# A change to a kernel

A Trainium2 kernel in raw Bass. Each change is traced through the code before it is run; then its result is given, and at the end why.

## The inputs

The reference program's inputs, by name, type and shape:

~~~text
x: float32 [4096, 128]
adj: float32 [4096, 4096]
L0_gnn_W1: float32 [128, 128]
L0_gnn_b1: float32 [128]
L0_gnn_W2: float32 [128, 128]
L0_gnn_b2: float32 [128]
L1_gnn_ff0_w: float32 [2, 128, 128]
L1_gnn_ff1_w: float32 [2, 128, 128]
L1_gnn_attn_w: float32 [2, 256]
L1_gnn_g1: float32 [128]
L1_gnn_b1: float32 [128]
L1_gnn_g2: float32 [128]
L1_gnn_b2: float32 [128]
~~~

## The kernel

This version passes the check below. Parts that the changes do not touch are left out, as marked.

~~~python
import math
from contextlib import ExitStack
import concourse.bass as bass
from concourse import mybir
F32 = mybir.dt.float32
BF16 = mybir.dt.bfloat16
U8 = mybir.dt.uint8
I32 = mybir.dt.int32
ALU = mybir.AluOpType
ACT = mybir.ActivationFunctionType
AX_X = mybir.AxisListType.X
P = 128
GW = 512
BPG = GW // P
WIDE = 1024
JB = 2
RING = 4
SLOPE = 0.01
WINDOW = 48.0
LN_EPS = 1e-5
# ... lines 21 to 30 left out
def at_turn(count):
    if isinstance(count, Count):
        assert count.start >= 0, count.start
        return count.turn * count.step + count.start
    return count
def bcast(column, n):
    return column.unsqueeze(2).broadcast_to([column.shape[0], column.shape[1], n])
def build(nc, t, out):
    N, C = t["adj"].shape[0], t["W1"].shape[0]
    K = (t["weights"].shape[1] - C - 6) // (3 * C + 2)
    B = N // P
# ... lines 42 to 45 left out
    G = N // WIDE
    GB = WIDE // P
    NC = B // JB
# ... lines 49 to 54 left out
    with ctx:
        block_scope = ctx
        def sb(name, shape, dtype, scope=None):
            return (scope or block_scope).enter_context(nc.sbuf_tensor(name, shape, dtype))
        def sem(name):
            return block_scope.enter_context(nc.semaphore(name))
        W = sb("W", [P, 4, B, C], F32)
# ... lines 62 to 68 left out
        Z0, X1, Z1, ACC = range(4)
# ... lines 70 to 75 left out
        mixed = sb("mixed", [P, K, 2 * C + 1], F32)
# ... lines 77 to 81 left out
        half = sb("half", [P, B], F32)
# ... lines 83 to 97 left out
        early_st = sb("early_st", [P, GB], F32)
        early_rows = sb("early_rows", [GB, P], F32)
# ... lines 100 to 114 left out
        factor = sb("factor", [P, B], F32)
        capped = sb("capped", [P, GB], F32)
        log_part = sb("log_part", [P, GB], F32)
        has_sum = sb("has_sum", [P, GB], F32)
        drop = sb("drop", [P, GB], F32)
        fdrop = sb("fdrop", [P, GB], F32)
        inv = sb("inv", [P, GB], F32)
        sumsq = sb("sumsq", [P, GB], F32)
        rs = sb("rs", [P, GB], F32)
        fin_bn = sb("fin_bn", [P, GB, 6], F32)
        fin_mv = sb("fin_mv", [P, GB, 2], F32)
        fin_scale = sb("fin_scale", [P, GB], F32)
        fin_shift = sb("fin_shift", [P, GB], F32)
# ... lines 128 to 133 stand in the diff
        colacc = xT0
        raw_sums = xT0
        dinv_row = W[:, X1, :, :].rearrange("p b c -> p (b c)")
        rowbuf = W[:, Z1:ACC + 1, :, :].rearrange("p u b c -> p u (b c)")
        first = ExitStack()
# ... lines 139 to 155 left out
        A = sb("A", [P, B, 2 * C + 1], F32)
        numS = sb("numS", [P, WIDE], F32)
        mix = sb("mix", [P, GB, 2, C], F32)
        squares = sb("squares", [P, GB, C], F32)
        final = sb("final", [P, GB, C], F32)
        ps = ctx.enter_context(nc.psum_tensor("ps", [P, 8, GW], F32))
        def sems(names):
            return [sem(name) for name in names.split()]
        x_loaded = [sem(f"x_loaded{k}") for k in range(XP)]
        first_loaded, consts, skip_loaded, ident_ready, zeros_ready, skip_step, skip_ready = sems(
            "first_loaded consts skip_loaded ident_ready zeros_ready skip_step skip_ready")
        row_loaded = sems("row_loaded0 row_loaded1")
        half_loaded = sems("half_loaded0 half_loaded1")
        col_loaded = [sem(f"col_loaded{s}") for s in range(RING)]
        mask_stored = sems("mask_stored0 mask_stored1")
        mask_loaded = [sem(f"mask_loaded{s}") for s in range(TS)]
        xw_done, xw_ready, rowsum_done, deg_step, deg_ready, root_ready = sems(
            "xw_done xw_ready rowsum_done deg_step deg_ready root_ready")
        stat_ready, diag_ready, dinv_ready, pe_block, agg_done, h_summed, hT_ready, hw_done, g_ready, g_copied, mask_made, tile_step = sems(
            "stat_ready diag_ready dinv_ready pe_block agg_done h_summed hT_ready hw_done g_ready g_copied mask_made tile_step")
        own_ready, colown_done, colacc_done, colrow_ready, colpart_step = sems(
            "own_ready colown_done colacc_done colrow_ready colpart_step")
        weights_done, weights_read, gain_mix_ready, mix_step, products_ready, consts_ready, centred = sems(
            "weights_done weights_read gain_mix_ready mix_step products_ready consts_ready centred")
        raw_ready, tr_done, rows_ready, stats_ready, moments_ready, scale_ready, r2_ready, pool_step = sems(
            "raw_ready tr_done rows_ready stats_ready moments_ready scale_ready r2_ready pool_step")
        x1_ready, st_done, st_step, st_ready, s_turned, s_copied, s_stored = sems(
            "x1_ready st_done st_step st_ready s_turned s_copied s_stored")
        z_moved, early_step, early_ready, early_turned, early_copied, early_stored = sems(
            "z_moved early_step early_ready early_turned early_copied early_stored")
        span_turned, top_step, top_done = sems("span_turned top_step top_done")
        mix_turned, mixT_ready, mix_done, mix_ready, z_done, z_read = sems(
            "mix_turned mixT_ready mix_done mix_ready z_done z_read")
        span_step, span_ready, npass_step, npass_ready = sems("span_step span_ready npass_step npass_ready")
        gref_step, below_ready, inside_step, exp_ready, weigh_step, yw_ready = sems(
            "gref_step below_ready inside_step exp_ready weigh_step yw_ready")
        row_in, row_capped, row_ready, relu_made, t_made, chunk_done = sems(
            "row_in row_capped row_ready relu_made t_made chunk_done")
        ref_step, drop_ready, factor_ready, kept = sems("ref_step drop_ready factor_ready kept")
        num_copied, fold_done, fold_read, inv_ready, att_made, squared, rs_step, rs_ready = sems(
            "num_copied fold_done fold_read inv_ready att_made squared rs_step rs_ready")
        y_scaled, y_ready, exp_y_ready, part_summed, sum_ready = sems(
            "y_scaled y_ready exp_y_ready part_summed sum_ready")
# ... lines 199 to 206 stand in the diff
        def block_of(tensor, b):
            return tensor[:, bass.ds(b, 1), :].rearrange("p o n -> p (o n)")
        def row_of(tensor, g):
            return tensor[:, bass.ds(g * GW, GW)]
        def bank(g):
# ... lines 212 to 214 left out
        def group(k):
            return slice(k * BPG, (k + 1) * BPG)
        def cols(k, n=P):
            return slice(k * n, (k + 1) * n)
# ... lines 219 to 235 left out
        PHASE = NC
# ... lines 237 to 246 left out
        def blocks_of(k, part=None):
            lo = k * GB + (0 if part is None else part * BPG)
            return slice(lo, lo + (GB if part is None else BPG))
        def half_of(part):
            return slice(part * BPG, (part + 1) * BPG)
        def mixed_half(part, which):
            return mix[:, half_of(part), bass.ds(which, 1), :].rearrange("p b o c -> p b (o c)")
# ... lines 254 to 259 stand in the diff
        block = ctx.enter_context(nc.Block())
        @block.sync
        def _(sp):
            for k in range(XP):
                sp.dma_start(xT0[:, cols(k, N // XP)], t["xT"][:, cols(k, N // XP)]).then_inc(x_loaded[k], 16)
            for b in range(B):
                u = b % RING
                sp.wait_ge(rowsum_done, b + 1)
                for lo, hi in row_parts(b):
                    sp.dma_start(rowbuf[:, b % 2, lo:hi], adj_rows[b, :, lo:hi])\
                        .then_inc((row_loaded if hi == N else half_loaded)[b % 2], 16)
                sp.wait_ge(pe_block, b + 1)
                if b >= RING:
                    sp.wait_ge(colacc_done, b - RING + 1)
                sp.dma_start(colbuf[:, u, :], adj_cols[b, :, :]).then_inc(col_loaded[u], 16)
                if b == WEIGHTS_AT:
                    sp.dma_start(weights[:, 0:t["weights"].shape[1]], t["weights"]).then_inc(consts, 16)
            sp.wait_ge(colacc_done, B - 2)
            for u in range(AHEAD):
                sp.wait_ge(rowsum_done, B + ROW_CREDIT)
                sp.dma_start(rowbuf[:, u, :], dram_block(adj_cols, u)).then_inc(row_loaded[u], 16)
            sp.wait_ge(colrow_ready, B - 1)
            sp.dma_start(raw_sums, t["xT"]).then_inc(skip_loaded, 16)
            def reload(u, b, turn):
                sp.wait_ge(pe_block, turn + (1 + MASK_CREDIT))
                sp.wait_ge(mask_made, turn + (1 + MASK_CREDIT))
                sp.dma_start(colbuf[:, u, :], dram_block(adj_cols, b)).then_inc(col_loaded[u], 16)
            for u in range(RING):
                reload(u, AHEAD + u, u)
            for n in range(AHEAD):
                sp.wait_ge(pe_block, RING + n + (1 + MASK_CREDIT))
                sp.wait_ge(mask_made, RING + n + (1 + MASK_CREDIT))
                sp.dma_start(late(n)[0], dram_block(adj_cols, late(n)[1])).then_inc(row_loaded[n], 16)
            with sp.Fori(1, ROUNDS) as i:
# ... lines 294 to 297 left out
            def source_row(h, g):
                sp.dma_start(Rrow[:, g % 2, :], s_dram[bass.ds(h, 1), cols(g, WIDE)].rearrange("o n -> (o n)").partition_broadcast(P))\
                    .then_inc(row_in, 16)
            def store(f, k):
                sp.wait_ge(out_ready, at_turn(f + 1))
                sp.dma_start(out_v[:, blocks_of(k), :], final[:, :, :]).then_inc(stored, 16)
            def phase(q, g, next_h, f):
                for c in range(NC):
                    sp.wait_ge(t_made, at_turn(q * (G * NC) + (g * NC + c + 1)))
                    sp.dma_start(mring[:, c % TS, :, :],
                                 mask_dram[cols(c, JB), :, cols(g, WIDE)].rearrange("b p n -> p b n"))\
                        .then_inc(mask_loaded[c % TS], 16)
                    if c == 6:
                        if isinstance(q, int) and g == 0:
                            sp.wait_ge(s_stored, 16)
                        else:
                            sp.wait_ge(relu_made, at_turn(q * (G * NC) + g * NC))
                        source_row(next_h, (g + 1) % G)
                    if c == NC - 1 and f is not None:
                        store(f, (g - 2) % G)
            for n in range(LATE):
                turn = B - LATE + n
                sp.wait_ge(mask_made, turn + (1 + MASK_CREDIT))
                sp.dma_start(dram_block(mask_dram, late(n)[1]), mtile[:, turn % SN, :]).then_inc(mask_stored[turn % SN], 16)
            sp.wait_ge(early_stored, 16)
            source_row(0, 0)
            sp.wait_ge(agg_done, 2 * NG)
            for s in range(SN):
                sp.wait_ge(mask_stored[s], 16 * (B // SN) + STORE_CREDIT)
            sp.sem_inc(stored, 16)
            n = None
            for g in range(G):
                if g == G - 1:
                    more = more_passes(sp)
                phase(0, g, 0 if g < G - 1 else (more == 0), None)
            with sp.Fori(0, more * 2 + 1) as turn:
                q = Count(turn, 1, 1)
                for g in range(G):
# ... lines 336 to 345 stand in the diff
            pool.memset(ident[:, :], 0.0).then_inc(ident_ready, 1)
            pool.memset(half[:, :], -0.5).then_inc(ident_ready, 1)
            pool.wait_ge(ident_ready, 2)
            pool.affine_select(out=ident[:, :], in_=ident[:, :], compare_op=ALU.not_equal, fill=1.0, base=0,
                               pattern=[[-1, P]], channel_multiplier=1).then_inc(ident_ready, 1)
# ... lines 351 to 355 left out
            pool.memset(mixed[:, :, 2 * C:2 * C + 1], 1.0 / C).then_inc(consts_ready, 1)
            def spread_scale(b):
                pool.wait_ge(diag_ready, b + 1)
                pool.partition_all_reduce(dinv_row[:, cols(b)], diag[:, b % RING, :], P, bass.bass_isa.ReduceOp.add)\
                    .then_inc(dinv_ready, 1)
            for b in range(1, B):
# ... lines 362 to 364 left out
                pool.partition_all_reduce(colrow[:, b % 2, :], colacc[:, cols(b)], P, bass.bass_isa.ReduceOp.add)\
# ... lines 366 to 381 left out
            for k in range(NG):
                own = raw_sums[:, cols(k, GW)]
                pool.tensor_scalar(own, own, b2_col, None, ALU.add).then_inc(skip_step, 1)
                pool.wait_ge(skip_step, k + 1)
                pool.tensor_tensor(own, own, dinv_row[:, cols(k, GW)], ALU.mult).then_inc(skip_ready, 1)
# ... lines 387 to 391 left out
            def scale_rows(k):
                pool.wait_ge(moments_ready, k + 1)
                pstep(pool.tensor_tensor(rstd[:, group(k)], mv[:, group(k), 1], eps_all[:, group(k)], ALU.add))
                pool.tensor_tensor(rstd[:, group(k)], rstd[:, group(k)], half[:, group(k)], ALU.pow).then_inc(scale_ready, 1)
            def scale_again(k, n):
                pool.wait_ge(scale_ready, k + n)
                own = slice(k * BPG, (k + n) * BPG)
                r = r2[:, own]
                pstep(pool.tensor_tensor(r, rstd[:, own], rstd[:, own], ALU.mult))
                pstep(pool.tensor_tensor(r, r, mv[:, own, 1], ALU.mult))
                pstep(pool.tensor_scalar(r, r, LN_EPS, 1.0, ALU.add, ALU.mult))
                pool.tensor_tensor(r, r, half[:, own], ALU.pow).then_inc(r2_ready, n)
# ... lines 404 to 409 left out
            def row_scale(m, part):
                u = m * 2 + part
                pool.wait_ge(squared, at_turn(u + 1))
                pool.sem_inc(pool_gate, 1)
                pool.tensor_scalar(rs[:, half_of(part)], sumsq[:, half_of(part)], 1.0 / C, LN_EPS, ALU.mult, ALU.add)\
                    .then_inc(rs_step, 1)
                pool.wait_ge(rs_step, at_turn(u + 1))
                pool.tensor_tensor(rs[:, half_of(part)], rs[:, half_of(part)], half[:, 0:BPG], ALU.pow).then_inc(rs_ready, 1)
            def final_scale(f):
                pool.wait_ge(fin_moments, at_turn(f + 1))
                pool.sem_inc(pool_gate, 1)
                pool.tensor_scalar(fin_scale[:, :], fin_mv[:, :, 1], LN_EPS, 1.0, ALU.add, ALU.mult).then_inc(fin_step, 1)
                pool.wait_ge(fin_step, at_turn(f + 1))
                pool.tensor_tensor(fin_scale[:, :], fin_scale[:, :], half[:, 0:GB], ALU.pow).then_inc(fin_scaled, 1)
            for g in range(1, G):
                for part in range(2):
                    row_scale(g - 1, part)
            more = more_passes(pool)
            with pool.Fori(0, more * 2 + 1) as turn:
                q = Count(turn, 1, 1)
                for g in range(G):
                    final_scale(q * G + (g - G))
# ... lines 432 to 446 stand in the diff
            act.wait_ge(zeros_ready, 3)
            act.activation(small[:, 10:11], small[:, 9:10], ACT.Sqrt)
            for s in range(SN):
                act.sem_inc(mask_stored[s], STORE_CREDIT)
# ... lines 451 to 453 left out
            for b in range(B):
                parts = row_parts(b)
                for part, (lo, hi) in enumerate(parts):
# ... lines 457 to 466 left out
            for head in range(K):
                at = (1 - head) * C
                act.activation(mixed[:, head, at:at + C], ps[:, 0, cols(head)], ACT.Copy).then_inc(weights_read, 1)
# ... lines 470 to 477 left out
            for turn, (u, b) in enumerate(FIRST_TURNS):
# ... lines 479 to 484 left out
            act.activation(small[:, 11:12], small[:, 8:9], ACT.Exp)
# ... lines 486 to 495 left out
            act.activation(early_rows[:, :], ps[0:GB, 1, 0:P], ACT.Copy).then_inc(early_copied, 1)
# ... lines 497 to 503 left out
            for head in range(K):
                at = head * C
                act.activation(mixed[:, head, at:at + C], ps[:, 1, cols(K + head)], ACT.Copy).then_inc(mix_ready, 1)
# ... lines 507 to 511 left out
            act.dma_start(s_dram.rearrange("k (b p) -> (k b) p", p=P)[GB:K * B, :], s_rows[GB:K * B, :]).then_inc(s_stored, 16)
            def turn_weights(q):
                if not isinstance(q, int):
                    act.wait_ge(relu_made, at_turn(q * (G * NC)))
                act.wait_ge(below_ready, at_turn(q + 1))
                act.activation(ratio[:, :], below[:, :], ACT.Exp, scale=1.0 - SLOPE)
                act.activation(weight[:, :], below[:, :], ACT.Exp, scale=SLOPE).then_inc(exp_ready, 1)
                act.wait_ge(exp_ready, at_turn(q + 1))
            def exp_row(ph, slot):
                act.wait_ge(row_capped, at_turn(ph + 1))
                act.activation(Rrow[:, slot, :], Rrow[:, slot, :], ACT.Exp, scale=1.0 - SLOPE).then_inc(row_ready, 1)
            def relus(q, g, c):
# ... lines 524 to 527 left out
                for j in range(JB):
                    last = act.activation(T[:, c % TS, j, :], Rrow[:, g % 2, :], ACT.Relu,
                                          scale=ratio[:, c * JB + j:c * JB + j + 1], bias=small[:, 8:9])
                last.then_inc(relu_made, 1)
            def exp_factor(q, g):
                act.wait_ge(drop_ready, at_turn(q * G + (g - G + 1)))
                act.activation(factor[:, blocks_of(g)], drop[:, :], ACT.Exp).then_inc(factor_ready, 1)
            def copy_sums(m, k):
                act.wait_ge(chunk_done, at_turn(m * NC + (NC + TS)))
                if not (isinstance(m, int) and m == 0):
                    act.wait_ge(fold_done, at_turn(m * 2))
                lo = (k % 2) * 2
                act.activation(numS[:, :], ps[:, lo:lo + 2, :].rearrange("p a n -> p (a n)"), ACT.Copy).then_inc(num_copied, 2)
            def copy_half(q, part):
                m = q * G + (G - 1)
                if part == 0:
                    act.wait_ge(half_done, at_turn(q + 1))
                    act.wait_ge(fold_done, at_turn(m * 2))
                else:
                    act.wait_ge(chunk_done, at_turn(m * NC + (NC + TS)))
                    act.sem_inc(act_gate, 1)
                act.activation(numS[:, cols(part, GW)], ps[:, (G - 1) % 2 * 2 + part, :], ACT.Copy).then_inc(num_copied, 1)
            def square(m, h, part):
                u = m * 2 + part
                act.wait_ge(att_made, at_turn(u + 1))
                act.sem_inc(act_gate, 1)
                for i in range(part * BPG, (part + 1) * BPG):
                    last = act.activation(squares[:, i, :], mix[:, i, bass.ds(1 - h, 1), :].rearrange("p o c -> p (o c)"),
                                          ACT.Square, accum_out=sumsq[:, i:i + 1])
                last.then_inc(squared, 1)
            def scale_y(m, h, part):
                u = m * 2 + part
                act.wait_ge(rs_ready, at_turn(u + 1))
                act.sem_inc(act_gate, 1)
                for i in range(part * BPG, (part + 1) * BPG):
                    last = act.activation(mix[:, i, bass.ds(1 - h, 1), :].rearrange("p o c -> p (o c)"),
                                          mix[:, i, bass.ds(h, 1), :].rearrange("p o c -> p (o c)"),
                                          ACT.Copy, scale=rs[:, i:i + 1])
                last.then_inc(y_scaled, 1)
            def exp_y(m, h, part):
                u = m * 2 + part
                act.wait_ge(y_ready, at_turn(u + 1))
                act.sem_inc(act_gate, 1)
                act.activation(mixed_half(part, h), mixed_half(part, 1 - h), ACT.Exp, scale=float(K),
                               bias=exp_shift[:, :]).then_inc(exp_y_ready, 1)
            def final_rows(f, k, dst, part):
                if part == 0:
                    act.wait_ge(fin_shifted, at_turn(f + 1))
                    act.wait_ge(stored, at_turn(f * 16 + 16))
                    act.sem_inc(act_gate, 1)
                for i in range(part * BPG, (part + 1) * BPG):
                    last = act.activation(final[:, i, :], W[:, bass.ds(dst, 1), k * GB + i, :].rearrange("p o c -> p (o c)"),
                                          ACT.Identity, scale=fin_scale[:, i:i + 1], bias=fin_shift[:, i:i + 1])
                if part == 1:
                    last.then_inc(out_ready, 1)
            def ending(s, m, h, k, finish, last_pass):
# ... lines 584 to 591 left out
                if s in (14, 18):
                    exp_y(m, h, (s - 14) // 4)
                if s in (25, 26) and finish:
                    final_rows(m - 2, k, ACC - 3 * h, s - 25)
            turn_weights(0)
            exp_row(0, 0)
            for g in range(G):
                for c in range(NC):
# ... lines 600 to 606 stand in the diff
                            ending(c + PHASE * (back - 1), g - back, 0, g - back, False, None)
            copy_half(0, 0)
            more = more_passes(act)
            with act.Fori(0, more * 2 + 1) as turn:
                q = Count(turn, 1, 1)
                turn_weights(q)
                for g in range(G):
                    for c in range(NC):
# ... lines 615 to 621 stand in the diff
                            ending(c + PHASE * (back - 1), q * G + (g - back), h, (g - back) % G, True, q - 1)
# ... lines 623 to 642 stand in the diff
            v.sem_inc(mask_made, MASK_CREDIT)
            v.sem_inc(t_made, TS)
            v.memset(zeros[:, :], 0.0).then_inc(zeros_ready, 1)
            v.memset(small[:, 8:9], -1.0).then_inc(zeros_ready, 1)
            v.memset(small[:, 9:10], 1.0).then_inc(zeros_ready, 1)
            v.memset(exp_shift[:, :], 1.0 - LOG_K).then_inc(zeros_ready, 1)
            v.wait_ge(ident_ready, 4)
            DS = 7
            for b in range(B):
# ... lines 652 to 655 left out
                else:
                    before, own, rest = (b - 1) % RING, cols(b), slice((b + 1) * P, N)
                    if b == 1:
                        v.tensor_copy(colacc[:, own], colbuf[:, before, own]).then_inc(colown_done, 1)
                    else:
                        v.wait_ge(colacc_done, b - 1)
                        v.tensor_tensor(colacc[:, own], colacc[:, own], colbuf[:, before, own], ALU.add).then_inc(colown_done, 1)
# ... lines 663 to 686 left out
                v.reciprocal(small[:, 4:5], small[:, 3:4]).then_inc(deg_step, 1)
# ... lines 688 to 700 left out
                own = colbuf[:, u, cols(b)]
# ... lines 702 to 715 left out
            def add_first_bias(k):
                v.wait_ge(agg_done, k + 1)
                v.wait_ge(dinv_ready, (k + 1) * BPG)
# ... lines 719 to 740 left out
            for head in range(K):
                at = (1 - head) * C
                v.tensor_reduce(row_mean[:, head:head + 1], mixed[:, head, at:at + C], AX_X, ALU.add).then_inc(mix_step, 1)
# ... lines 744 to 750 left out
            def add_self(block, b):
                own = block[:, bass.ds(b * P, P)]
                v.tensor_tensor(own, own, ident[:, :], ALU.add).then_inc(own_ready, 1)
            def make_mask(turn, block, b, tile, stored):
                v.wait_ge(mask_stored[tile], stored)
                v.tensor_scalar(mtile[:, tile, :], block, 0.0, None, ALU.is_gt).then_inc(tile_step, 1)
                v.wait_ge(tile_step, turn + 1)
                own = mtile[:, tile, bass.ds(b * P, P)]
                v.tensor_tensor(own, own, ident_u8[:, :], ALU.max).then_inc(mask_made, 1)
# ... lines 760 to 789 left out
            def add_features(k):
                v.wait_ge(agg_done, NG + k + 1)
                v.wait_ge(skip_ready, k + 1)
                own = raw_sums[:, cols(k, GW)]
                v.tensor_tensor(own, ps[:, k, :], own, ALU.add).then_inc(raw_ready, 1)
# ... lines 795 to 812 left out
            for k in range(NG - 1):
# ... lines 814 to 818 left out
                if k == EARLY - 3:
# ... lines 820 to 822 left out
                    v.tensor_tensor(early_st[:, :], ps[:, 0, 0:2 * K * GB].rearrange("p (b m) -> p m b", m=2 * K)[:, 0, :],
                                    rstd[:, 0:GB], ALU.mult).then_inc(early_step, 1)
                    v.wait_ge(early_step, 1)
                    v.tensor_tensor(early_st[:, :], early_st[:, :], r2[:, 0:GB], ALU.mult).then_inc(early_step, 1)
# ... lines 827 to 873 left out
            def weigh(q, c):
                if not isinstance(q, int):
                    v.wait_ge(chunk_done, at_turn(q * (G * NC) + (c + 1 + TS - NC)))
# ... lines 877 to 880 left out
            def mask(q, g, c):
                at = q * (G * NC) + (g * NC + c)
                v.wait_ge(mask_loaded[c % TS], at_turn(q * (G * NC // TS * 16) + (g * (NC // TS) + c // TS + 1) * 16))
# ... lines 884 to 904 left out
            def reference(q, h, new_head, g, s):
                at = q * (G * 4) + (g * 4 + 2 * G - 4 * G)
                own = ref[:, blocks_of(g)]
# ... lines 908 to 930 left out
            def take_sums(m, k, part, first_pass, bank=4):
                u = m * 2 + part
                v.wait_ge(fold_done, at_turn(u + 1))
                blocks = blocks_of(k, part)
                if first_pass:
                    v.tensor_copy(A[:, blocks, :], ps[:, 4:4 + BPG, 0:2 * C + 1]).then_inc(fold_read, 1)
                else:
                    if part == 0:
                        v.wait_ge(factor_ready, at_turn(m - (G - 2)))
                        v.wait_ge(kept, at_turn(m - (G - 2)))
                    for i, b in enumerate(range(k * GB + part * BPG, k * GB + (part + 1) * BPG)):
                        last = v.scalar_tensor_tensor(out=A[:, b, :], in0=ps[:, bank + i, 0:2 * C + 1], scalar=factor[:, b:b + 1],
                                                      in1=A[:, b, :], op0=ALU.mult, op1=ALU.add)
                    last.then_inc(fold_read, 1)
            def mix_rows(m, h, k, part):
                u = m * 2 + part
                v.wait_ge(fold_read, at_turn(u + 1))
                v.reciprocal(inv[:, half_of(part)], A[:, blocks_of(k, part), 2 * C]).then_inc(inv_ready, 1)
                v.wait_ge(inv_ready, at_turn(u + 1))
                v.sem_inc(dve_gate, 1)
# ... lines 951 to 956 left out
            def add_bias(m, h, part):
                u = m * 2 + part
                v.wait_ge(y_scaled, at_turn(u + 1))
                v.sem_inc(dve_gate, 1)
                y = mixed_half(part, 1 - h)
                v.tensor_tensor(y, y, head_slice(y_bias, h).unsqueeze(1).broadcast_to([P, BPG, C]), ALU.add).then_inc(y_ready, 1)
            def elu(m, h, k, part, stage):
                u = m * 2 + part
                blocks = blocks_of(k, part)
                total = plane(ACC - 3 * h, blocks)
                if stage == 0:
                    v.wait_ge(y_ready, at_turn(u + 1))
                    v.sem_inc(dve_gate, 1)
                    v.scalar_tensor_tensor(out=total, in0=mixed_half(part, 1 - h), scalar=-1.0 / K,
                                           in1=plane(X1 + 2 * h, blocks), op0=ALU.max, op1=ALU.add).then_inc(part_summed, 1)
                else:
                    v.wait_ge(exp_y_ready, at_turn(u + 1))
                    v.wait_ge(part_summed, at_turn(u + 1))
                    v.sem_inc(dve_gate, 1)
                    v.scalar_tensor_tensor(out=total, in0=mixed_half(part, h), scalar=1.0 / K,
                                           in1=total, op0=ALU.min, op1=ALU.add).then_inc(sum_ready, 1)
            def final_stats(m, h, k, part):
                f = m - 2
                v.wait_ge(sum_ready, at_turn(m * 2 + part + 1))
                v.sem_inc(dve_gate, 1)
                for i in range(part * BPG, (part + 1) * BPG):
                    last = v.bn_stats(fin_bn[:, i, :], W[:, bass.ds(ACC - 3 * h, 1), k * GB + i, :].rearrange("p o c -> p (o c)"))
                last.then_inc(fin_stats, 1)
            def final_moments(f):
                v.wait_ge(fin_stats, at_turn(f * 2 + 2))
                v.sem_inc(dve_gate, 1)
# ... lines 988 to 1027 left out
            for r in range(Z_FIRST, Z_FIRST + Z_MOVED):
                v.wait_ge(z_done, r + 1)
                for i in range(2):
                    b = 2 * r + i
                    last = v.tensor_scalar(W[:, Z0:Z1 + 1:2, b, :],
                                           ps[:, 2 + r % Z_BANKS, cols(i, 2 * C)].rearrange("p (h c) -> p h c", h=K),
                                           rstd[:, b:b + 1], None, ALU.mult)
                last.then_inc(z_moved, 1)
            for g in range(G):
                if g == G - 1:
                    more = more_passes(v)
                for c in range(NC):
                    mask(0, g, c)
                    if g == 0:
                        if c + 1 < NC:
# ... lines 1043 to 1057 left out
                    if g == 2 and c == 5:
                        v.memset(A[:, blocks_of(G - 1), :], 0.0).then_inc(kept, 1)
                        v.memset(factor[:, blocks_of(G - 1)], 1.0).then_inc(factor_ready, 1)
# ... lines 1061 to 1063 left out
                    if g == G - 1:
                        if c == 9:
                            v.tensor_copy(gref[:, CUR:CUR + 1], gref[:, bass.ds(more == 0, 1)]).then_inc(gref_step, 1)
                        if c == 10:
                            v.wait_ge(gref_step, 3)
# ... lines 1069 to 1075 stand in the diff
            with v.Fori(0, more * 2 + 1) as turn:
                q = Count(turn, 1, 1)
                weigh_weights(q)
                weigh(q, 0)
                for g in range(G):
                    for c in range(NC):
                        mask(q, g, c)
                        if g == 0 and c + 1 < NC:
# ... lines 1084 to 1088 left out
                        if g == G - 1:
                            if c == 9:
                                v.tensor_copy(gref[:, CUR:CUR + 1], gref[:, bass.ds(turn + 1 == more, 1)]).then_inc(gref_step, 1)
                            if c == 10:
                                v.wait_ge(gref_step, at_turn(q * 2 + 3))
# ... lines 1094 to 1160 stand in the diff
                return pe.matmul(*args, skip_group_check=True, **kw)
            def zero_banks(start, stop, k):
                return multiply(ps[:, k, :], zeros[:, 0:P], zeros[:, :], start=start, stop=stop)
            def aggregate(u, blocks):
                for k in range(NG):
                    last = multiply(ps[:, k, :], stat[:, u, :], blocks[:, u, cols(k, GW)], start=False, stop=False)
                return last
            def times_w2(k):
                pe.wait_ge(hT_ready, k + 1)
                for ib in range(BPG):
                    last = multiply(ps[:, k, cols(ib)], hT[:, k % HB, cols(ib)], w2[:, :], start=True, stop=True)
                last.then_inc(hw_done, 1)
            pe.sem_inc(pe_block, COL_CREDIT)
            pe.sem_inc(chunk_done, TS)
            pe.wait_ge(first_loaded, 16)
            for k in range(NG):
                pe.wait_ge(x_loaded[k * XP // NG], 16)
                for b in range(k * BPG, (k + 1) * BPG):
                    last = multiply(ps[:, k, cols(b % BPG)], xT0[:, cols(b)], w1[:, :], start=True, stop=True)
# ... lines 1180 to 1196 left out
            for i in range(NG + SN):
                k = i
                if k < NG:
                    last = multiply(ps[:, k, :], stat[:, u, :], colbuf[:, u, cols(k, GW)], start=False, stop=k < NG - 1)
                    last.then_inc(agg_done if k < NG - 1 else pe_block, 1)
                if k == NG - 1:
                    multiply(ps[:, k, 0:2], zeros[:, 0:P], zeros[:, 0:2], start=False, stop=True).then_inc(agg_done, 1)
# ... lines 1204 to 1273 left out
            for k in range(2, NG):
# ... lines 1275 to 1281 left out
                if k == EARLY:
                    pe.wait_ge(x1_ready, 2)
                    pe.transpose(ps[0:GB, 1, 0:P], early_st[:, :], ident[:, :]).then_inc(early_turned, 1)
# ... lines 1285 to 1310 left out
            multiply(ps[:, 7, 0:2 * K], ones[0:2 * K, :], top_diag[:, :], start=True, stop=True).then_inc(top_done, 1)
# ... lines 1312 to 1315 left out
            def chunk(q, g, c):
                pe.wait_ge(t_made, at_turn(q * (G * NC) + (g * NC + c + TS + 1)))
                if g == 0:
                    pe.wait_ge(yw_ready, at_turn(q * NC + (c + 1)))
# ... lines 1320 to 1330 left out
            def chunk_half(q, g, c, part):
                if part == 0:
                    pe.wait_ge(t_made, at_turn(q * (G * NC) + (g * NC + c + TS + 1)))
# ... lines 1334 to 1338 left out
                elif c == NC - 1:
                    last.then_inc(half_done, 1)
            def fold_sums(m, h, part):
                u = m * 2 + part
                pe.wait_ge(num_copied, at_turn(u + 1))
                if not (isinstance(u, int) and u == 0):
                    pe.wait_ge(fold_read, at_turn(u))
                for ib in range(BPG):
                    last = multiply(ps[:, 4 + ib, 0:2 * C + 1], numS[:, cols(part * BPG + ib)],
                                    mixed[:, bass.ds(h, 1), :].rearrange("p o c -> p (o c)"), start=True, stop=True)
                last.then_inc(fold_done, 1)
# ... lines 1350 to 1352 left out
            def halves(q, h):
                for c in range(SPLIT, NC):
# ... lines 1355 to 1357 left out
            for g in range(G):
                for c in range(NC):
# ... lines 1360 to 1369 left out
            with pe.Fori(0, more * 2 + 1) as turn:
                q = Count(turn, 1, 1)
                for g in range(G):
                    for c in range(NC):
                        if g == G - 1 and c >= SPLIT:
                            chunk_half(q, g, c, 0)
                        else:
                            chunk(q, g, c)
                        ending(c, q * G + (g - 1), (turn >= more) if g >= 1 else (turn > more), g >= 1)
                halves(q, turn >= more)
# ... lines 1380 to 1387 stand in the diff
    import numpy as np
    from concourse import bacc
    from concourse.bass_utils import run_bass_kernel_spmd
    ff0, ff1, attn = np.asarray(L1_gnn_ff0_w), np.asarray(L1_gnn_ff1_w), np.asarray(L1_gnn_attn_w)
    heads, c = ff0.shape[0], ff0.shape[1]
# ... lines 1393 to 1406 left out
~~~

## The check

Each version is built for the chip and then run in the instruction-level simulator with its race detector on. The run must end, and the outputs must be finite and agree with the reference within bounds. A version can fail by a data race, a semaphore race, a deadlock, NaN or inf, wrong values, a read of memory that it has not written, or a refusal by the build. The simulator fills memory that was never written with NaN and refuses most reads of bytes that still belong to an earlier tile. The race detector takes semaphore waits and drains, with what follows from them, as order. Queue order serves between TensorE's matmuls and transposes, except in the row-tile case below; on another engine it does not order a compute instruction's write after an earlier compute instruction's read, whatever the distance. It also counts as data races, when nothing orders them, two engines on one PSUM bank and 32-partition quadrant, reads included; two matmuls from different row tiles of one tiling mode into one bank and quadrant; and two Pool instructions in which different Q7 cores both read or both write the same 16 partitions, the cores being counted from each operand's start partition. A wait on an engine's compute instruction covers its earlier compute instructions. Most reads of SBUF or PSUM bytes last written under another tensor's name are refused, padding included.

## Change 1, to the kernel above

~~~diff
--- before.py
+++ after.py
@@ -128,6 +128,7 @@
         tail_bn = sb("tail_bn", [P, GB, 6], F32)
         tail_mv = sb("tail_mv", [P, GB, 2], F32)
         tail_scale = sb("tail_scale", [P, GB], F32)
+        tail_shift = sb("tail_shift", [P, BPG], F32)
         exp_shift = sb("exp_shift", [P, 1], F32)
         x1 = W[:, X1, :, :]
         xT0 = W[:, Z0, :, :].rearrange("p b c -> p (b c)")
@@ -199,8 +200,8 @@
         fin_stats, fin_moments, fin_step, fin_scaled, fin_shifted, out_ready, stored = sems(
             "fin_stats fin_moments fin_step fin_scaled fin_shifted out_ready stored")
         act_gate, dve_gate, pool_gate, sp_gate = sems("act_gate dve_gate pool_gate sp_gate")
-        half_done, tail_mixed, tail_stats, tail_moments, tail_step, tail_scaled, tail_ready = sems(
-            "half_done tail_mixed tail_stats tail_moments tail_step tail_scaled tail_ready")
+        half_done, tail_mixed, tail_stats, tail_moments, tail_step, tail_scaled, tail_shifted, tail_ready = sems(
+            "half_done tail_mixed tail_stats tail_moments tail_step tail_scaled tail_shifted tail_ready")
         adj_rows = t["adj"].rearrange("(b p) n -> b p n", p=P)
         adj_cols = t["adjT"].rearrange("(b p) n -> b p n", p=P)
         out_v = out.rearrange("(b p) c -> p b c", p=P)
@@ -254,6 +255,7 @@
         tail_rows = numS[:, :].rearrange("p (b c) -> p b c", c=C)
         SPLIT = NC - TS
         LOG_K = math.log(K)
+        PIECES = [slice(0, BPG), slice(BPG, BPG + 2), slice(BPG + 2, GB)]
         TAIL_BANK = 0
         def plane(which, blocks):
             return W[:, bass.ds(which, 1), blocks, :].rearrange("p o b c -> p (o b) c")
@@ -336,10 +338,10 @@
                     phase(q, g, (turn >= more) if g < G - 1 else (turn + 1 >= more), q * G + (g - G))
             last_phase = Count(more, 2 * G, 2 * G - 1)
             store(last_phase - 3, G - 2)
-            for part in range(2):
-                sp.wait_ge(tail_ready, part + 1)
-                sp.dma_start(out_v[:, blocks_of(G - 1, part), :], tail_rows[:, half_of(part), :]).then_inc(stored, 16)
-            sp.wait_ge(stored, at_turn((last_phase + 1) * 16))
+            for n, own in enumerate(PIECES):
+                sp.wait_ge(tail_ready, n + 1)
+                sp.dma_start(out_v[:, (G - 1) * GB + own.start:(G - 1) * GB + own.stop, :], tail_rows[:, own, :]).then_inc(stored, 16)
+            sp.wait_ge(stored, at_turn((last_phase + 2) * 16))
             sp.sem_inc(sp_gate, 1)
         @block.gpsimd
         def _(pool):
@@ -432,15 +434,22 @@
                     for part in range(2):
                         row_scale(q * G + (g - 1), part)
             last_phase = Count(more, 2 * G, 2 * G - 1)
-            row_scale(last_phase, 0)
+            def tail_row_scale(n):
+                own = PIECES[n]
+                pool.wait_ge(squared, at_turn(last_phase * 2 + (n + 1)))
+                pool.sem_inc(pool_gate, 1)
+                pool.tensor_scalar(rs[:, own], sumsq[:, own], 1.0 / C, LN_EPS, ALU.mult, ALU.add).then_inc(rs_step, 1)
+                pool.wait_ge(rs_step, at_turn(last_phase * 2 + (n + 1)))
+                pool.tensor_tensor(rs[:, own], rs[:, own], half[:, own], ALU.pow).then_inc(rs_ready, 1)
+            tail_row_scale(0)
             final_scale(last_phase - 3)
-            row_scale(last_phase, 1)
-            for part in range(2):
-                own = tail_scale[:, half_of(part)]
-                pool.wait_ge(tail_moments, part + 1)
-                pool.tensor_scalar(own, tail_mv[:, half_of(part), 1], LN_EPS, 1.0, ALU.add, ALU.mult).then_inc(tail_step, 1)
-                pool.wait_ge(tail_step, part + 1)
-                pool.tensor_tensor(own, own, half[:, 0:BPG], ALU.pow).then_inc(tail_scaled, 1)
+            tail_row_scale(1)
+            tail_row_scale(2)
+            for n, own in enumerate(PIECES):
+                pool.wait_ge(tail_moments, n + 1)
+                pool.tensor_scalar(tail_scale[:, own], tail_mv[:, own, 1], LN_EPS, 1.0, ALU.add, ALU.mult).then_inc(tail_step, 1)
+                pool.wait_ge(tail_step, n + 1)
+                pool.tensor_tensor(tail_scale[:, own], tail_scale[:, own], half[:, own], ALU.pow).then_inc(tail_scaled, 1)
         @block.scalar
         def _(act):
             act.dma_start(w1[:, :], t["W1"]).then_inc(first_loaded, 16)
@@ -600,7 +609,7 @@
                     relus(0, g, c)
                     if g == 0 and TS <= c + 1 < TS + ZR - Z_WAITING:
                         read_z(Z_WAITING + c + 1 - TS)
-                    if c == 13:
+                    if c == (13 if g < G - 1 else NC - 1):
                         exp_row(g + 1, (g + 1) % 2)
                     for back in (2, 1):
                         if g >= back:
@@ -615,7 +624,7 @@
                         relus(q, g, c)
                         if c == 8:
                             exp_factor(q, g)
-                        if c == 13:
+                        if c == (13 if g < G - 1 else NC - 1):
                             exp_row(q * G + (g + 1), (g + 1) % 2)
                         for back in (2, 1):
                             h = (turn >= more) if g >= back else (turn > more)
@@ -623,20 +632,32 @@
                 copy_half(q, 0)
             last_phase = Count(more, 2 * G, 2 * G - 1)
             previous = last_phase - 1
-            def tail_square(part):
-                for i in range(part * BPG, (part + 1) * BPG):
+            def tail_square(n):
+                for i in range(PIECES[n].start, PIECES[n].stop):
                     act.wait_ge(tail_mixed, i + 1)
                     last = act.activation(squares[:, i, :], mix[:, i, 0, :], ACT.Square, accum_out=sumsq[:, i:i + 1])
                 last.then_inc(squared, 1)
+            def tail_exp(n):
+                act.wait_ge(y_ready, at_turn(last_phase * 2 + (n + 1)))
+                act.sem_inc(act_gate, 1)
+                act.activation(mix[:, PIECES[n], 1, :], mix[:, PIECES[n], 0, :], ACT.Exp, scale=float(K),
+                               bias=exp_shift[:, :]).then_inc(exp_y_ready, 1)
             scale_y(previous, 1, 1)
             exp_y(previous, 1, 1)
             tail_square(0)
             copy_half(Count(more, 2, 1), 1)
-            exp_y(last_phase, 1, 0)
+            tail_exp(0)
             tail_square(1)
+            tail_square(2)
+            tail_exp(1)
             final_rows(previous - 2, G - 2, ACC - 3, 0)
-            exp_y(last_phase, 1, 1)
+            tail_exp(2)
             final_rows(previous - 2, G - 2, ACC - 3, 1)
+            act.wait_ge(tail_shifted, 1)
+            for i in range(BPG):
+                last = act.activation(tail_rows[:, i, :], W[:, Z0, (G - 1) * GB + i, :], ACT.Identity,
+                                      scale=tail_scale[:, i:i + 1], bias=tail_shift[:, i:i + 1])
+            last.then_inc(tail_ready, 1)
         @block.vector
         def _(v):
             v.sem_inc(rowsum_done, ROW_CREDIT)
@@ -1069,7 +1090,7 @@
                             set_window(1, more == 0)
                         if c in (10, 11):
                             set_inside(1, more == 0, c - 10)
-                        if c == 12:
+                        if c == NC - 1:
                             cap_row(G, 0)
                     elif c == 12:
                         cap_row(g + 1, (g + 1) % 2)
@@ -1094,67 +1115,100 @@
                                 set_window(q + 1, turn + 1 >= more)
                             if c in (10, 11):
                                 set_inside(q + 1, turn + 1 >= more, c - 10)
-                            if c == 12:
+                            if c == NC - 1:
                                 cap_row(q * G + G, 0)
                         elif c == 12:
                             cap_row(q * G + (g + 1), (g + 1) % 2)
             last_phase = Count(more, 2 * G, 2 * G - 1)
             previous = last_phase - 1
-            def tail_mix(part):
-                v.wait_ge(fold_read, at_turn(last_phase * 2 + part + 1))
-                v.reciprocal(inv[:, half_of(part)], A[:, blocks_of(G - 1, part), 2 * C]).then_inc(inv_ready, 1)
-                v.wait_ge(inv_ready, at_turn(last_phase * 2 + part + 1))
+            def tail_sums(n):
+                own = PIECES[n]
+                for i in range(own.start, own.stop):
+                    b = (G - 1) * GB + i
+                    v.wait_ge(fold_done, at_turn(last_phase * 2 + (2 + i - BPG)))
+                    last = v.scalar_tensor_tensor(out=A[:, b, :], in0=ps[:, TAIL_BANK + i - BPG, 0:2 * C + 1],
+                                                  scalar=factor[:, b:b + 1], in1=A[:, b, :], op0=ALU.mult, op1=ALU.add)
+                last.then_inc(fold_read, 1)
+            def tail_mix(n):
+                own = PIECES[n]
+                v.wait_ge(fold_read, at_turn(last_phase * 2 + (n + 1)))
+                v.reciprocal(inv[:, own], A[:, (G - 1) * GB + own.start:(G - 1) * GB + own.stop, 2 * C]).then_inc(inv_ready, 1)
+                v.wait_ge(inv_ready, at_turn(last_phase * 2 + (n + 1)))
                 v.sem_inc(dve_gate, 1)
-                for i in range(part * BPG, (part + 1) * BPG):
+                for i in range(own.start, own.stop):
                     b = (G - 1) * GB + i
                     v.scalar_tensor_tensor(out=mix[:, i, :, :], in0=A[:, b, 0:2 * C].rearrange("p (o c) -> p o c", o=2),
                                            scalar=inv[:, i:i + 1], in1=W[:, X1:X1 + 2, b, :],
                                            op0=ALU.mult, op1=ALU.add).then_inc(tail_mixed, 1)
-            def tail_y(part):
-                v.wait_ge(rs_ready, at_turn(last_phase * 2 + part + 1))
+            def tail_y(n):
+                v.wait_ge(rs_ready, at_turn(last_phase * 2 + (n + 1)))
                 v.sem_inc(dve_gate, 1)
-                for i in range(part * BPG, (part + 1) * BPG):
+                for i in range(PIECES[n].start, PIECES[n].stop):
                     last = v.scalar_tensor_tensor(out=mix[:, i, 0, :], in0=mix[:, i, 1, :], scalar=rs[:, i:i + 1],
                                                   in1=y_bias[:, 1, :], op0=ALU.mult, op1=ALU.add)
                 last.then_inc(y_ready, 1)
-            def tail_norm(part):
-                v.wait_ge(sum_ready, at_turn(last_phase * 2 + part + 1))
+            def tail_elu(n, stage):
+                own = PIECES[n]
+                blocks = slice((G - 1) * GB + own.start, (G - 1) * GB + own.stop)
+                total = W[:, Z0, blocks, :]
+                if stage == 0:
+                    v.wait_ge(y_ready, at_turn(last_phase * 2 + (n + 1)))
+                    v.sem_inc(dve_gate, 1)
+                    v.scalar_tensor_tensor(out=total, in0=mix[:, own, 0, :], scalar=-1.0 / K, in1=W[:, ACC, blocks, :],
+                                           op0=ALU.max, op1=ALU.add).then_inc(part_summed, 1)
+                else:
+                    v.wait_ge(exp_y_ready, at_turn(last_phase * 2 + (n + 1)))
+                    v.wait_ge(part_summed, at_turn(last_phase * 2 + (n + 1)))
+                    v.sem_inc(dve_gate, 1)
+                    v.scalar_tensor_tensor(out=total, in0=mix[:, own, 1, :], scalar=1.0 / K, in1=total,
+                                           op0=ALU.min, op1=ALU.add).then_inc(sum_ready, 1)
+            def tail_norm(n):
+                own = range(PIECES[n].start, PIECES[n].stop)
+                v.wait_ge(sum_ready, at_turn(last_phase * 2 + (n + 1)))
                 v.sem_inc(dve_gate, 1)
-                for i in range(part * BPG, (part + 1) * BPG):
+                for i in own:
                     last = v.bn_stats(tail_bn[:, i, :], W[:, Z0, (G - 1) * GB + i, :])
                 last.then_inc(tail_stats, 1)
-                v.wait_ge(tail_stats, part + 1)
-                for i in range(part * BPG, (part + 1) * BPG):
+                v.wait_ge(tail_stats, n + 1)
+                for i in own:
                     last = v.bn_aggr(tail_mv[:, i, :], tail_bn[:, i, :])
                 last.then_inc(tail_moments, 1)
-            def tail_write(part):
-                v.wait_ge(tail_scaled, part + 1)
-                for i in range(part * BPG, (part + 1) * BPG):
+            def tail_write(n):
+                v.wait_ge(tail_scaled, n + 1)
+                for i in range(PIECES[n].start, PIECES[n].stop):
                     last = v.tensor_scalar(tail_rows[:, i, :], W[:, Z0, (G - 1) * GB + i, :], tail_mv[:, i, 0:1],
                                            tail_scale[:, i:i + 1], ALU.subtract, ALU.mult)
                 last.then_inc(tail_ready, 1)
             elu(previous, 1, G - 2, 0, 1)
+            final_stats(previous, 1, G - 2, 0)
             add_bias(previous, 1, 1)
             for stage in range(2):
                 elu(previous, 1, G - 2, 1, stage)
             take_sums(last_phase, G - 1, 0, False)
             tail_mix(0)
-            for part in range(2):
-                final_stats(previous, 1, G - 2, part)
+            final_stats(previous, 1, G - 2, 1)
             final_moments(previous - 2)
             tail_y(0)
-            take_sums(last_phase, G - 1, 1, False, TAIL_BANK)
-            tail_mix(1)
+            for n in (1, 2):
+                tail_sums(n)
+                tail_mix(n)
             final_shift(previous - 2)
-            for stage in range(2):
-                elu(last_phase, 1, G - 1, 0, stage)
-            tail_norm(0)
             tail_y(1)
             for stage in range(2):
-                elu(last_phase, 1, G - 1, 1, stage)
+                tail_elu(0, stage)
+            tail_y(2)
+            for stage in range(2):
+                tail_elu(1, stage)
+            tail_norm(0)
+            for stage in range(2):
+                tail_elu(2, stage)
             tail_norm(1)
-            for part in range(2):
-                tail_write(part)
+            tail_norm(2)
+            v.wait_ge(tail_scaled, 1)
+            v.scalar_tensor_tensor(out=tail_shift[:, :], in0=tail_mv[:, 0:BPG, 0], scalar=-1.0, in1=tail_scale[:, 0:BPG],
+                                   op0=ALU.mult, op1=ALU.mult).then_inc(tail_shifted, 1)
+            tail_write(1)
+            tail_write(2)
         @block.tensor
         def _(pe):
             def multiply(*args, **kw):
@@ -1380,8 +1434,8 @@
             last_phase = Count(more, 2 * G, 2 * G - 1)
             pe.wait_ge(num_copied, at_turn(last_phase * 2 + 2))
             for ib in range(BPG):
-                last = multiply(ps[:, TAIL_BANK + ib, 0:2 * C + 1], numS[:, cols(BPG + ib)], mixed[:, 1, :], start=True, stop=True)
-            last.then_inc(fold_done, 1)
+                multiply(ps[:, TAIL_BANK + ib, 0:2 * C + 1], numS[:, cols(BPG + ib)], mixed[:, 1, :], start=True, stop=True)\
+                    .then_inc(fold_done, 1)
 _INS = ["xT", "adj", "adjT", "W1", "weights"]
 def kernel(x, adj, L0_gnn_W1, L0_gnn_b1, L0_gnn_W2, L0_gnn_b2, L1_gnn_ff0_w, L1_gnn_ff1_w, L1_gnn_attn_w,
            L1_gnn_g1, L1_gnn_b1, L1_gnn_g2, L1_gnn_b2):
~~~

### Trace

1. The diff, in order.
 - Adds `tail_shift` [P, BPG] and semaphore `tail_shifted`.
 - Adds `PIECES`: blocks 0-3, 4-5, 6-7 of the last phase.
 - Sync queue: three output stores, gated by `tail_ready` 1, 2, 3. The final wait on `stored` rises by 16.
 - Pool: `tail_row_scale` over three pieces (`rs`, `sumsq`, `squared`, `rs_step`, `rs_ready`), then `tail_scale` over three pieces.
 - Scalar: `exp_row` of the last g moves from chunk 13 to NC - 1. `tail_square`, `tail_exp` go by piece. The queue ends with a new write of `tail_rows` blocks 0-3.
 - Vector: `cap_row` of the last g moves from 12 to NC - 1. New `tail_sums`, `tail_elu`; tail functions go by piece; `tail_shift` is made; `tail_write` runs for 1 and 2 only.
 - Tensor: the four last fold matmuls each increment `fold_done`.

2. Fold counts. With L = `last_phase`, part 0 takes `fold_done` to 2L+1, then the four matmuls give 2L+2 to 2L+5. `tail_sums` waits for `last_phase * 2 + (2 + i - BPG)`: i = 4 waits 2L+2, i = 7 waits 2L+5. Does Vector read a bank that TensorE is writing? Matmul ib targets bank `TAIL_BANK + ib`, and the read of bank i - BPG follows that matmul's own increment; the next matmul is in another bank. Closed by the increment on each matmul.

3. Bank 3 and `numS`. `copy_half(..., 1)` reads bank 3 when (G-1)%2 is 1, and the matmuls wait `num_copied` at 2L+2 first. `tail_rows` is a view of `numS`: are blocks 0-3 overwritten while TensorE still reads them? The Scalar write waits `tail_shifted`, which follows Vector's `fold_done` waits to 2L+5, so all folds are over. Closed.

4. The piece counts. `squared` goes 2L+1, 2L+2, 2L+3, and Pool waits `last_phase * 2 + (n + 1)`, matching. `rs_ready`, `y_ready`, `exp_y_ready`, `part_summed`, `sum_ready` and `fold_read` each get three increments with the same wait form. `tail_mixed` reaches 8, and `tail_square` waits i + 1 to 8. `y_ready` starts at 2L because `add_bias(previous, 1, 1)` runs before `tail_y(0)`. These agree.

5. Hazards in `mix`, `rs`. `tail_y` overwrites `mix[:, i, 0, :]` that Square read; it waits `rs_ready`, which follows `squared`. `tail_exp` overwrites `mix[..., 1, :]` that `tail_y` read; it waits `y_ready`. Pool rewrites `rs` that `scale_y(previous, 1, 1)` read; that precedes `tail_square(0)` on the Scalar queue and the `squared` wait covers it. `half` is memset over all B columns, so `half[:, own]` is written. Closed.

6. Deadlock in the tail. Vector runs `tail_y(0)` after `final_moments`; Pool's `final_scale` sits between `tail_row_scale(0)` and (1), and its moments need only that. Scalar's `tail_exp(0)` needs `tail_y(0)`; `tail_square(1)` and (2) need `tail_mix(1)` and (2), which need the folds, which need `copy_half(..., 1)`, placed before `tail_exp(0)`. `final_rows` needs `fin_shifted`, made before `tail_y(1)`. `tail_exp(2)` needs `tail_y(2)`, which needs `tail_square(2)`, earlier on Scalar. No cycle.

7. Moved row work. `exp_row` follows `relus` of NC - 1 and waits `row_capped`; Vector's `cap_row` follows `mask` of NC - 1, whose chunk is made by then. The endings' bodies are partly left out, so their interplay at this chunk cannot be read fully; nothing printed makes a cycle.

8. `stored`. The first `sem_inc` gives 16. Store f = L - 3 brings it to (L - 1) * 16; three further stores give (L + 2) * 16, as waited.

9. New value. The Identity activation computes x * scale + `tail_shift`, with shift = -mean * scale, equal to (x - mean) * scale. The Trainium skill's ScalarE page gives the form func(scale * in + bias), so the value is right. `tail_mv` and `tail_scale` of piece 0 are ordered by `tail_norm(0)` and `v.wait_ge(tail_scaled, 1)`.

10. Who increments `tail_ready`? Scalar: after its four rows, `last.then_inc(tail_ready, 1)`. Vector: `tail_write(1)` and `tail_write(2)`, each `last.then_inc(tail_ready, 1)`. Formerly Vector alone incremented it, part 0 then part 1. The sync queue does `sp.wait_ge(tail_ready, n + 1)` and stores `PIECES[n]`. Can the wait for 1 be met without Scalar?

11. After `tail_shifted`, Scalar writes four 128-wide rows. Vector meanwhile needs only `tail_scaled` 2, which Pool raises from `tail_moments` 2, with no dependence on Scalar's rows; it then writes two rows and increments. Nothing in `tail_write` waits for Scalar, and Scalar waits for nothing of `tail_write`. So value 1 may come from either queue. Scalar's four activations, at roughly a quarter microsecond each by the skill's figures, are longer than Vector's two short operations, so Vector may well come first. Then the store of blocks 0-3 starts while Scalar still writes them.

12. Do later waits repair it? The wait for 2 can likewise be met by Scalar plus (1), or by (1) plus (2). Only the wait for 3 is sure, and the first store has then been issued. The engines run as independent queues joined only by semaphores, as the Trainium skill's architecture page states, so queue position gives no order between them.

13. Weighing. The counts, banks, aliasing and new value hold. `tail_ready` receives increments from two unordered engines while the thresholds 1 and 2 name particular pieces. That is present on every schedule as an ambiguous wait; the data race on `tail_rows`, or stale rows, is its consequence. The forecast is a semaphore race at the sync queue's wait on `tail_ready`.

Verdict before the run: it fails with a semaphore race (chance of passing: 4 in 100).

### Result

The version failed with a semaphore race.

~~~text
SemaphoreRace: SP (I-816) waits for semaphore $234 tail_ready >= 1, which can be met by Activation (I-3035) (incremented it to 1) and also by DVE (I-6577) (incremented it to 2): on hardware the wait may pass after either.
~~~

## Trying a fix

Steps 10 and 11 found it. In the message, Activation's I-3035 is the Scalar rows' increment to 1, DVE's I-6577 a `tail_write` increment to 2, and SP's I-816 the wait for 1. Each writer needs its own count; `out_ready`, incremented by Scalar alone, can serve piece 0.

~~~diff
--- before.py
+++ after.py
@@ -340,5 +340,8 @@
             store(last_phase - 3, G - 2)
             for n, own in enumerate(PIECES):
-                sp.wait_ge(tail_ready, n + 1)
+                if n == 0:
+                    sp.wait_ge(out_ready, at_turn(last_phase - 1))
+                else:
+                    sp.wait_ge(tail_ready, n)
                 sp.dma_start(out_v[:, (G - 1) * GB + own.start:(G - 1) * GB + own.stop, :], tail_rows[:, own, :]).then_inc(stored, 16)
             sp.wait_ge(stored, at_turn((last_phase + 2) * 16))
@@ -658,5 +661,5 @@
                 last = act.activation(tail_rows[:, i, :], W[:, Z0, (G - 1) * GB + i, :], ACT.Identity,
                                       scale=tail_scale[:, i:i + 1], bias=tail_shift[:, i:i + 1])
-            last.then_inc(tail_ready, 1)
+            last.then_inc(out_ready, 1)
         @block.vector
         def _(v):
~~~

`final_rows(previous - 2, ...)` leaves `out_ready` at `last_phase - 2`, so the Scalar rows raise it to `last_phase - 1`, as waited. `tail_ready` then counts only Vector's pieces, 1 and 2. The three stores and the `stored` total are unchanged, and no semaphore is added. The remaining risk is a fault in the moved row work or the piecewise tail that the first message hid; the printed waits show none. Chance of passing: 87 in 100.

The patched version passed the check.

The run confirms that the separate counts remove the ambiguity and that nothing in the moved row work or the piecewise tail was hidden behind it, as far as the check reaches; the patched version was not run on a chip. The patch cures the fault. Separate counts are not the only cure: by the rule below, one wait for `tail_ready` at 3 ahead of all three stores would count every increment and so not race. This was not run.

## Why change 1 failed

The message shows the rule: a wait for a count races when an increment that it does not count can help to meet it in place of one that it counts, and is ordered neither after the wait nor after the increments that it counts. The wait for 1 was meant to count Scalar's increment, and Vector's were ordered after neither. Before the change only Vector incremented `tail_ready`, part 0 then part 1, so each value named its piece.

A chip could be harmed: by the Trainium skill's architecture page the engines run in parallel, joined only by semaphores, so the first store could send unwritten rows. That order was not run.

The trace in hindsight. The forecast was right, and steps 10 and 11 decided it.

Step 12 is right that two pairs can meet the wait for 2, so that wait is ambiguous as a count too, but its store reads no unwritten row. Value 2 needs at least one Vector increment, and `tail_write(1)` comes first, so blocks 4-5 are written whichever pair reaches 2. Only the store of blocks 0-3 is exposed.

Step 11 has a false figure: "roughly a quarter microsecond each". With `scale` and `bias` both pointer operands and N of 128, the ScalarE page gives 186 + 2 × 93 + 107, about 479 ns, or about 386 ns back to back. Its guess that Vector may come first was not met: the message has Activation first.

Step 7 left a doubt over left-out endings; the patched version keeps those lines and passed, which closes it as far as the check reaches.

To carry over. When a change moves one of several increments of a semaphore to another engine, check each wait on it: list the increments that the wait does not count, and whether each is ordered after the wait or after all the increments that it counts. Then, to see which data is exposed, check whether every set of increments that can reach the count contains the writer of what is read next.
